# A change to a kernel

A Trainium2 kernel in raw Bass. Each change is traced through the code before it is run; then its result is given, and at the end why.

## The inputs

From the reference program:

~~~python
kernel_name = 'mk_vit_tower_cls_d1_tok_img768_r4_bedf93'
~~~

The reference program's inputs, by name, type and shape:

~~~text
x: float32 [32, 3, 112, 112]
cls_tok: float32 [1, 1, 192]
L0_tok_w0: float32 [12, 3, 3, 3]
L0_tok_s0: float32 [12]
L0_tok_b0: float32 [12]
L0_tok_wdw: float32 [588, 1, 3, 3]
L0_tok_sdw: float32 [588]
L0_tok_bdw: float32 [588]
L0_tok_wpw: float32 [588, 12, 1, 1]
L0_tok_spw: float32 [588]
L0_tok_bpw: float32 [588]
L0_tok_w1: float32 [48, 12, 4, 4]
L0_tok_s1: float32 [48]
L0_tok_b1: float32 [48]
L0_tok_w2: float32 [48, 48, 2, 2]
L0_tok_s2: float32 [48]
L0_tok_b2: float32 [48]
L0_tok_w3: float32 [192, 48, 2, 2]
L0_tok_s3: float32 [192]
L0_tok_b3: float32 [192]
L0_attn_w1: float32 [16, 3]
L0_attn_b1: float32 [16]
L0_attn_w2: float32 [16, 16]
L0_attn_b2: float32 [16]
L0_attn_w3: float32 [192, 16]
L0_attn_b3: float32 [192]
L0_attn_freq: float32 [16]
L0_attn_deltas_abs: float32 [192]
L0_attn_bias: float32 [192]
L0_ffn_ln1_g: float32 [192]
L0_ffn_ln1_b: float32 [192]
L0_ffn_qkv_w: float32 [576, 192]
L0_ffn_proj_w: float32 [192, 192]
L0_ffn_proj_b: float32 [192]
L0_ffn_ln2_g: float32 [192]
L0_ffn_ln2_b: float32 [192]
L0_ffn_gate_w: float32 [8, 192]
L0_ffn_gate_b: float32 [8]
L0_ffn_w1: float32 [8, 768, 192]
L0_ffn_b1: float32 [8, 768]
L0_ffn_w2: float32 [8, 192, 768]
L0_ffn_b2: float32 [8, 192]
~~~

## The kernel

This version passes the check below. Parts that the changes do not touch are left out, as marked.

~~~python
import numpy as np
import concourse.bass as bass
from concourse import mybir
from contextlib import ExitStack
F32 = mybir.dt.float32
F32R = mybir.dt.float32r
U32 = mybir.dt.uint32
ALU = mybir.AluOpType
ACT = mybir.ActivationFunctionType
AX = mybir.AxisListType
B = 32
CI, C1, C2, D = 3, 12, 48, 192
G = 7
RS = 16
HW = RS // 2
NT = 2 * G
KX = 3 * (HW + 4) * CI
MA = C1 * (HW + 2)
MI = C1 * HW
N = B * RS
WR = 4 * MI + 4
TOK = G * G + 1
P2 = 64
PR = P2 + TOK
PT = 2 * TOK
NP = B // 2
DC = D // 2
NH, HD = 12, 16
HH = NH // 2
HID, NE = 768, 8
FC = HID // 128
TT = B * TOK // 128 + 1
TP = TT * 128
LAST = B * TOK - (TT - 1) * 128
GROUPS = [(t[0] * 128, min(len(t) * 128, B * TOK - t[0] * 128), t) for t in (range(0, 4), range(4, 7), range(7, 10), range(10, TT))]
NG = len(GROUPS)
LEAD = 3
KL = 2 * TOK
EPS = 1e-5
MAGIC = 12582912.0
TWO_PI_HI = 6.28125
TWO_PI_LO = 2 * np.pi - 6.28125
PI_MAX = 3.1415925
PK = dict(w0=(0, MA), w1=(120, 4 * 96), w2=(504, 2 * C2), w3=(600, 2 * D), eye=(984, 128), v=(1112, 12), g=(1124, 2 * NE))
PKW = 1140
QK = dict(qkv=(0, 2 * 3 * D), pw=(1152, 2 * D), gate=(1536, 2 * NE), ln=(1552, 8), mask=(1560, HH),
          k3=(1566, 6), t=(1572, TOK), w3=(1622, D), f=(1814, 85))
QKW = 1899
HV = HD + 1
def tower(nc, xtiles, wreg, pack, qpack, rows, ew1, ew2, cls, s3, b3, iota, kd, td, hd, rd, out):
    ctx = ExitStack()
    with ctx:
        def sb(name, shape, dt=F32):
            return ctx.enter_context(nc.sbuf_tensor(name, shape, dt))
        def sem(name):
            return ctx.enter_context(nc.semaphore(name))
# ... lines 57 to 66 left out
        x1 = sb("x1", [PR, D])
        H = sb("H", [PR, NP, D])
# ... lines 69 to 76 left out
        with ExitStack() as now:
            T = now.enter_context(nc.sbuf_tensor("T", [PR, D, TOK], F32))
# ... lines 79 to 82 left out
        with ExitStack() as now:
            def early(name, shape, dt=F32):
                return now.enter_context(nc.sbuf_tensor(name, shape, dt))
# ... lines 86 to 90 left out
            A = early("A", [MA, G, B, RS + 2])
# ... lines 92 to 112 left out
        with ExitStack() as now:
            def middle(name, shape):
                return now.enter_context(nc.sbuf_tensor(name, shape, F32))
            U = middle("U", [PR, D, NP])
# ... lines 117 to 121 left out
            V = middle("V", [PR, NP, NH, HV])
# ... lines 123 to 132 left out
        ps = ctx.enter_context(nc.psum_tensor("ps", [128, 8, 512], F32))
        def pkc(name, r, a=0, b=None):
            o, w = PK[name]
            return pk[0:r, o + a:o + (w if b is None else b)]
        def qkc(name, a=0, b=None, r=96):
            o, w = QK[name]
            return qk[0:r, o + a:o + (w if b is None else b)]
        s_const = sem("s_const")
        s_cls = sem("s_cls")
# ... lines 142 to 158 left out
        s_lc, s_lcv = sem("s_lc"), sem("s_lcv")
        s_z, s_zT, s_xT = sem("s_z"), sem("s_zT"), sem("s_xT")
        s_k, s_v, s_q, s_kb, s_V = (sem(n) for n in ("s_k", "s_v", "s_q", "s_kb", "s_V"))
        s_S, s_mx, s_sub, s_exp = (sem(n) for n in ("s_S", "s_mx", "s_sub", "s_exp"))
        s_PT, s_Pt, s_O, s_ri, s_o1, s_OT, s_oT = (sem(n) for n in ("s_PT", "s_Pt", "s_O", "s_ri", "s_o1", "s_OT", "s_oT"))
        s_pj, s_x1, s_st, s_R, s_z2, s_z2T, s_x2T = (sem(n) for n in
            ("s_pj", "s_x1", "s_st", "s_R", "s_z2", "s_z2T", "s_x2T"))
        s_rd, s_rl = sem("s_rd"), sem("s_rl")
        s_lg, s_lgc, s_d21, s_cwe, s_cw, s_ct, s_cT, s_b2 = (sem(n) for n in
# ... lines 168 to 174 left out
        def stages(i):
            return [not isinstance(i, int) or 0 <= i - j < NP for j in range(5)]
        def chunks_before(step):
            return (step[0] * (2 * NG) + step[1]) * FC
        def tiles_before(step):
            return (step[0] * 2 + step[1] // NG) * TT + GROUPS[step[1] % NG][2][0]
        def expert_of(step):
            return step[0] * 2 + step[1] // NG
        def is_one(step, last):
            return isinstance(step[0], int) and step[0] == 0 and step[1] <= last
        block = ctx.enter_context(nc.Block())
        @block.sync
        def _(sp):
            def load_region(gy, it):
                r = it * G + gy
                sp.dma_start(xin[:, gy], xtiles[bass.ds(r, 1)].rearrange("o p (s n) -> (o p) s n", s=2)).then_inc(s_x[gy], 16)
                sp.dma_start(wr[:, gy], wreg[bass.ds(r, 1)].rearrange("o p n -> (o p) n")).then_inc(s_w[gy], 16)
            def store_tokens(it):
                sp.wait_ge(s_hs, it + 1)
                for g in range(G):
                    sp.dma_start(hd[:, bass.ds(it + 1 + g * G, 1), :],
                                 hs[32 * (g % 4):32 * (g % 4) + B, g // 4, :].rearrange("b (o c) -> b o c", o=1)
                                 ).then_inc(s_hd, 16)
# ... lines 198 to 212 left out
            def next_region(gy, it):
                sp.wait_ge(s_D, it * NT + 2 * gy + 2)
                load_region(gy, it + 1)
            for gy in range(2):
                next_region(gy, 0)
            with sp.Fori(0, G - 2) as it:
                for gy in range(2, G):
                    next_region(gy, it)
# ... lines 221 to 230 left out
            def load_expert(e):
                sp.dma_start(w1f[:, :, :], ew1[bass.ds(e, 1)].rearrange("o p (k n) -> (o p) k n", k=2)).then_inc(s_wf, 16)
                sp.dma_start(w2f[:, :], ew2[bass.ds(e, 1)].rearrange("o p n -> (o p) n")).then_inc(s_wf, 16)
# ... lines 234 to 249 left out
            sp.dma_start(acc[0:LAST, TT - 1, :], rf[full:full + LAST]).then_inc(s_rl, 16)
            with sp.Fori(2, NE) as e:
                sp.wait_ge(s_w2s, e)
                load_expert(e)
# ... lines 254 to 261 left out
        def _(pe):
            mm = nc.tensor.matmul
            def conv0(k, it):
                t = it * NT + k
                gy, half = k % NT // 2, k % 2
                pe.wait_ge(s_xsp, t + 1)
                if k >= 2:
                    pe.wait_ge(s_A, t - 1)
                o = ps[0:MA, k % 2, 0:N]
                mm(o, w0h[:, :], xh[:, k % 2, :], start=True, stop=False)
                mm(o, w0l[:, :], xh[:, k % 2, :], start=False, stop=False)
                mm(o, w0h[:, :], xl[:, k % 2, :], start=False, stop=True).then_inc(s_conv0, 1)
            def depthwise(k, it):
# ... lines 275 to 282 left out
                for w in (wh, wl):
                    for dy in range(3):
                        mm(o, w[:, gy, dy * MI:(dy + 1) * MI], Ah[:, k % 2, :, dy:dy + RS],
                           start=(w is wh and dy == 0), stop=False)
                pe.wait_ge(s_Al, t + 1)
                for dy in range(3):
                    last = mm(o, wh[:, gy, dy * MI:(dy + 1) * MI], Al[:, k % 2, :, dy:dy + RS], start=False, stop=(dy == 2))
                last.then_inc(s_dw, 1)
            def pointwise(k, it):
                t = it * NT + k
                gy = k % NT // 2
                pe.wait_ge(s_B, t + 1)
                if k >= 1:
                    pe.wait_ge(s_C, t)
                o = ps[0:MI, 4, 0:N]
                mm(o, wh[0:MI, gy, 3 * MI:4 * MI], Bh[:, k % 2, :], start=True, stop=False)
                mm(o, wl[0:MI, gy, 3 * MI:4 * MI], Bh[:, k % 2, :], start=False, stop=False)
                pe.wait_ge(s_Bl, t + 1)
                mm(o, wh[0:MI, gy, 3 * MI:4 * MI], Bl[:, k % 2, :], start=False, stop=True).then_inc(s_pw, 1)
            def conv1(k, it):
                t = it * NT + k
                gy, half = k % NT // 2, k % 2
                pe.wait_ge(s_D, t + 1)
                if half == 0 and k >= 4:
                    pe.wait_ge(s_E, it * G + k // 2 - (1 if gy else 0))
                for dy in range(4):
                    last = mm(ps[0:96, 5 + gy % 2, half * 128:half * 128 + 128], pkc("w1", MI, dy * 96, dy * 96 + 96),
                              Dt[:, k % 2, :, dy:RS:4], start=(dy == 0), stop=(dy == 3))
                if half:
                    last.then_inc(s_conv1, 1)
            def conv2(it):
                pe.wait_ge(s_E, (it + 1) * G)
                for half in range(2):
                    for dy in range(2):
                        last = mm(ps[64 * half:64 * half + C2, 7, 0:G * 64], pkc("w2", 96, dy * C2, dy * C2 + C2),
                                  Et[:, :, half].rearrange("p g b (o d) -> p g (b o) d", d=2)[:, :, :, dy],
                                  start=(dy == 0), stop=(dy == 1))
                last.then_inc(s_conv2, 1)
            def conv3(it):
                pe.wait_ge(s_F, it + 1)
                for g, n in ((0, 4), (1, 3)):
                    for dy in range(2):
                        last = mm(ps[0:32 * n, 7, g * D:(g + 1) * D],
                                  Ft[:, 4 * g:4 * g + n, :].rearrange("p g (b d) -> p (g b) d", d=2)[:, :, dy],
                                  pkc("w3", 112, dy * D, dy * D + D), start=(dy == 0), stop=(dy == 1))
                last.then_inc(s_conv3, 1)
# ... lines 329 to 345 left out
            def slot(k, it, more=4):
                if more > 3:
                    conv0(k + 3, it)
                if more > 2:
                    depthwise(k + 2, it)
                if more > 1:
                    pointwise(k + 1, it)
                conv1(k, it)
                if k == NT:
                    conv2(it)
                if k == NT + 1:
                    conv3(it)
            for k in range(LEAD):
                slot(k, 0)
            with pe.Fori(0, G - 1) as it:
                for k in range(LEAD, NT + LEAD):
                    slot(k, it)
# ... lines 363 to 373 left out
                        pe.wait_ge(s_lcv, n - 7)
                    for c in range(32):
                        ch = j * 32 + c
                        last = mm(ps[p * P2:p * P2 + TOK, n % 8, c * NP:(c + 1) * NP], T[p * P2:p * P2 + TOK, ch, :],
                                  U[p * P2:p * P2 + TOK, ch, :], start=True, stop=True)
                    last.then_inc(s_lc, 1)
            pe.wait_ge(s_lcv, 12)
            eye = pkc("eye", PR, 0, PR)
            def scores(i):
                pe.wait_ge(s_q, i + 1)
                pe.wait_ge(s_kb, i + 1)
                for p, m in ((0, P2), (1, TOK)):
                    for h in range(2):
                        last = mm(ps[p * P2:p * P2 + m, 3 + h, 0:HH * TOK], qT[:, h, p * P2:p * P2 + m],
                                  kb[:, h, :, p * P2:p * P2 + TOK], start=True, stop=True)
                last.then_inc(s_S, 1)
            def z_transpose(i):
                pe.wait_ge(s_z, i + 1)
                for h in range(2):
                    last = nc.tensor.transpose(ps[0:DC, 0, h * PR:(h + 1) * PR], z1[:, h * DC:(h + 1) * DC], eye)
                last.then_inc(s_zT, 1)
            def p_transpose(i):
                pe.wait_ge(s_exp, i + 1)
                for b in range(3):
                    for h in range(4):
                        last = nc.tensor.transpose(ps[0:PR, 5 + b, h * PR:(h + 1) * PR], Pb[:, b * 4 + h, :], eye)
                    last.then_inc(s_PT, 1)
            def o_transpose(i):
                pe.wait_ge(s_o1, i + 1)
                for h in range(2):
                    last = nc.tensor.transpose(ps[0:DC, 2, h * PR:(h + 1) * PR], o1[:, h * DC:(h + 1) * DC], eye)
                last.then_inc(s_OT, 1)
            def project(c, bank, at):
                for h in range(2):
                    last = mm(ps[0:DC, bank, at:at + PR], qkc("qkv", h * 3 * D + c * DC, h * 3 * D + (c + 1) * DC),
                              xT[:, h, :], start=(h == 0), stop=(h == 1))
                return last
            def project_k(i):
                pe.wait_ge(s_xT, i + 1)
                project(2, 1, 0)
                project(3, 1, PR).then_inc(s_k, 1)
            def project_qv(i):
                project(0, 2, 0)
                project(1, 2, PR)
                for h in range(2):
                    last = mm(ps[0:PR, 2, 256:256 + D], xT[:, h, :], qkc("qkv", h * 3 * D + 2 * D, (h + 1) * 3 * D),
                              start=(h == 0), stop=(h == 1))
                last.then_inc(s_v, 1)
            def project_out(i):
                for h in range(2):
                    mm(ps[0:PR, 0, 0:D], oT[:, h, :], qkc("pw", h * D, (h + 1) * D), start=(h == 0), stop=False)
                mm(ps[0:PR, 0, 0:D], row[0:1, D + NE:D + NE + PR], row[0:1, 0:D], start=False, stop=True).then_inc(s_pj, 1)
            def attend(i):
                pe.wait_ge(s_V, i + 1)
                pe.wait_ge(s_Pt, 3 * i + 3)
                for h in range(NH):
                    last = mm(ps[0:PR, 5, h * HV:(h + 1) * HV], Pt[:, h, :],
                              V[:, bass.ds(i, 1), h, :].rearrange("p o d -> p (o d)"), start=True, stop=True)
                last.then_inc(s_O, 1)
            def z2_transpose(i):
                pe.wait_ge(s_z2, i + 1)
                for h in range(2):
                    last = nc.tensor.transpose(ps[:, 1, h * PR:(h + 1) * PR], z2[:, h * 128:(h + 1) * 128], eye)
                last.then_inc(s_z2T, 1)
            def tile(i):
                a, b, c, d, e = stages(i)
                if b:
                    scores(i - 1)
                if a:
                    if e:
                        pe.wait_ge(s_x1, i - 3)
                    z_transpose(i)
                if c:
                    if d:
                        pe.wait_ge(s_o1, i - 2)
                    p_transpose(i - 2)
                if d:
                    if b:
                        pe.wait_ge(s_V, i)
                    o_transpose(i - 3)
                if a:
                    if b and e:
                        pe.wait_ge(s_x2T, i - 4)
                    project_k(i)
                if d:
                    pe.wait_ge(s_oT, i - 2)
                if a:
                    project_qv(i)
                if d:
                    if a:
                        pe.wait_ge(s_xT, i + 1)
                    else:
                        pe.wait_ge(s_x1, i - 3)
                    project_out(i - 3)
                if c:
                    attend(i - 2)
                if e:
                    if a:
                        pe.wait_ge(s_kb, i + 1)
                    else:
                        pe.wait_ge(s_x2T, i - 4)
                    z2_transpose(i - 4)
            for i in range(4):
                tile(i)
            with pe.Fori(4, NP) as i:
                tile(i)
            for i in range(NP, NP + 4):
                tile(i)
            pe.wait_ge(s_x2T, NP)
            for i in range(TT):
                o = ps[:, 7, i * NE:(i + 1) * NE]
                mm(o, xA[:, i * 128:(i + 1) * 128], pkc("g", 128, 0, NE), start=True, stop=False)
                mm(o, xB[0:D - 128, i * 128:(i + 1) * 128], pkc("g", D - 128, NE, 2 * NE), start=False, stop=False)
                last = mm(o, row[0:1, D + NE:D + NE + 128], row[0:1, D:D + NE], start=False, stop=True)
            last.then_inc(s_lg, 1)
            def layer1(step):
                g, e = step[1] % NG, step[1] // NG % 2
                t0, nt, _ = GROUPS[g]
                if g == 0:
                    pe.wait_ge(s_w1s, expert_of(step) + 1)
                if is_one(step, NG - 1):
                    pe.wait_ge(s_xs, g + 1)
                c64 = D - 128
                for c in range(FC):
                    n = chunks_before(step) + c
                    if not (is_one(step, 0) and c < 4):
                        pe.wait_ge(s_h, n - 3)
                    o = ps[:, (step[1] * FC + c) % 4, 0:nt]
                    k = slice(c * 128, (c + 1) * 128)
                    x = slice(t0, t0 + nt)
                    mm(o, w1h[:, e, 0, k], xAh[:, x], start=True, stop=False)
                    mm(o, w1h[:, e, 0, k], xAl[:, x], start=False, stop=False)
                    mm(o, w1l[:, e, 0, k], xAh[:, x], start=False, stop=False)
                    mm(o, w1h[:, e, 1, k], xBs[:, x], start=False, stop=False)
                    mm(o, w1l[0:c64, e, 1, k], xBs[0:c64, x], start=False, stop=True).then_inc(s_l1, 1)
            def layer2(step):
                e = step[1] // NG
                _, nt, tiles = GROUPS[step[1] % NG]
                pe.wait_ge(s_w2s, expert_of(step) + 1)
                pe.wait_ge(s_lo, chunks_before(step) + FC)
                if not is_one(step, 0):
                    pe.wait_ge(s_acc, tiles_before(step))
                for j, i in enumerate(tiles):
                    p = 128 if i < TT - 1 else LAST
                    for c in range(FC):
                        t = slice(j * 128, j * 128 + p)
                        a, b = hh[:, step[1] % 2, c, t], hl[:, step[1] % 2, c, t]
                        mm(ps[0:p, 4 + j, 0:2 * D], a, w2s[:, e, c].rearrange("p s n -> p (s n)"),
                           start=(c == 0), stop=False, skip_group_check=True)
                        last = mm(ps[0:p, 4 + j, 0:D], b, w2s[:, e, c, 0], start=False, stop=(c == FC - 1),
                                  skip_group_check=True)
                    last.then_inc(s_l2, 1)
            layer1((0, 0))
            pe.wait_ge(s_cw, 1)
            for i in range(TT):
                nc.tensor.transpose(ps[0:NE, 4 + i // 4, (i % 4) * 128:(i % 4 + 1) * 128], cw[:, i, :], pkc("eye", 128)
                                    ).then_inc(s_ct, 1)
            pe.wait_ge(s_cT, 4)
            for i in range(TT):
                p = 128 if i < TT - 1 else LAST
                if i >= 4:
                    pe.wait_ge(s_b2, i - 3)
                mm(ps[0:p, 4 + i % 4, 0:D], cT[:, i * 128:i * 128 + p], b2e[:, :], start=True, stop=True).then_inc(s_acc0, 1)
            def experts(ep, last):
                for s in range(2 * NG):
                    if not (last and s + 1 == 2 * NG):
                        layer1((ep, s + 1))
                    if is_one((ep, s), 0):
                        pe.wait_ge(s_b2, TT)
                    layer2((ep, s))
            experts(0, False)
            with pe.Fori(1, NE // 2 - 1) as ep:
                experts(ep, False)
            experts(NE // 2 - 1, True)
        @block.scalar
        def _(act):
            fn = nc.scalar.activation
            def gelu_conv0(k, it):
                half = k % 2
                act.wait_ge(s_conv0, it * NT + k + 1)
                for o in (Ah[:, k % 2], A[:, k % G]):
                    last = fn(o[:, :, 1:1 + RS], ps[0:MA, k % 2, 0:N].rearrange("p (b r) -> p b r", b=B), ACT.Gelu,
                              scale=pkc("v", MA, 2 * half, 2 * half + 1), bias=pkc("v", MA, 2 * half + 1, 2 * half + 2))
                last.then_inc(s_A, 1)
            def gelu_dw(k, it):
                gy = k % NT // 2
                act.wait_ge(s_dw, it * NT + k + 1)
                for o in (Bh, Bt):
                    last = fn(o[:, k % 2, :], ps[0:MI, 2 + k % 2, 0:N], ACT.Gelu, scale=wr[0:MI, gy, 4 * MI:4 * MI + 1],
                              bias=wr[0:MI, gy, 4 * MI + 1:4 * MI + 2])
                last.then_inc(s_B, 1)
            def gelu_region(k, it):
                gy = k % NT // 2
                act.wait_ge(s_C, it * NT + k + 1)
                fn(Dt[:, k % 2], Ct[:, k % 2, :].rearrange("p (b r) -> p b r", b=B), ACT.Gelu,
                   bias=wr[0:MI, gy, 4 * MI + 3:4 * MI + 4]).then_inc(s_D, 1)
            def gelu_conv1(gy, it):
                act.wait_ge(s_conv1, it * G + gy + 1)
                fn(Et[:, gy % G], ps[0:96, 5 + gy % G % 2, 0:256].rearrange("p (s b o) -> p s b o", s=2, b=B), ACT.Gelu,
                   scale=pkc("v", 96, 4, 5), bias=pkc("v", 96, 5, 6)).then_inc(s_E, 1)
            def gelu_conv2(it):
                act.wait_ge(s_conv2, it + 1)
                for half in range(2):
                    p = slice(64 * half, 64 * half + C2)
                    last = fn(Ft[p, :, :], ps[p, 7, 0:G * 64].rearrange("p (g n) -> p g n", g=G), ACT.Gelu,
                              scale=pk[p, PK["v"][0] + 6:PK["v"][0] + 7], bias=pk[p, PK["v"][0] + 7:PK["v"][0] + 8])
                last.then_inc(s_F, 1)
            act.wait_ge(s_fdve, 6)
            fn(fa[:, 5, :], fa[:, 3, :], ACT.Sin).then_inc(s_fact, 1)
            gelu_conv0(0, 0)
            gelu_conv0(1, 0)
            act.wait_ge(s_fdve, 12)
            fn(fa[:, 4, :], fa[:, 3, :], ACT.Sin).then_inc(s_fact, 1)
            for h in range(2):
                last = fn(kt[:, 1, h, :], qkc("t"), ACT.Exp, scale=kt[:, 0, 0, h:h + 1])
            last.then_inc(s_fact, 1)
            gelu_dw(0, 0)
            gelu_conv0(2, 0)
            gelu_dw(1, 0)
            def slot(k, it, more=4):
                if k % 2 == 0 and k >= 2:
                    gelu_conv1(k // 2 - 1, it)
                if k == NT + 1:
                    gelu_conv2(it)
                if more > 3:
                    gelu_conv0(k + 3, it)
                gelu_region(k, it)
                if more > 2:
                    gelu_dw(k + 2, it)
            for k in range(LEAD):
                slot(k, 0)
            with act.Fori(0, G - 1) as it:
                for k in range(LEAD, NT + LEAD):
                    slot(k, it)
            for k in range(LEAD, NT):
                slot(k, G - 1, NT - k)
            gelu_conv1(G - 1, G - 1)
            gelu_conv2(G - 1)
            act.wait_ge(s_pb0, 2)
            def xT_copy(i):
                act.wait_ge(s_zT, i + 1)
                for h in range(2):
                    last = fn(xT[:, h, :], ps[0:DC, 0, h * PR:(h + 1) * PR], ACT.Identity,
                              scale=qkc("ln", h, h + 1), bias=qkc("ln", 2 + h, 3 + h))
                last.then_inc(s_xT, 1)
            def pt_copy(i):
                for b in range(3):
                    act.wait_ge(s_PT, 3 * i + b + 1)
                    fn(Pt[:, b * 4:b * 4 + 4, :], ps[0:PR, 5 + b, 0:4 * PR].rearrange("p (h n) -> p h n", h=4),
                       ACT.Copy).then_inc(s_Pt, 1)
            def oT_copy(i):
                act.wait_ge(s_OT, i + 1)
                fn(oT[:, :, :], ps[0:DC, 2, 0:2 * PR].rearrange("p (h n) -> p h n", h=2), ACT.Copy).then_inc(s_oT, 1)
            def q_copy(i):
                act.wait_ge(s_v, i + 1)
                if not (isinstance(i, int) and i == 0):
                    act.wait_ge(s_S, i)
                fn(qT[:, :, :], ps[0:DC, 2, 0:2 * PR].rearrange("p (h n) -> p h n", h=2), ACT.Copy).then_inc(s_q, 1)
            def v_copy(i):
                fn(V[:, bass.ds(i, 1), :, 0:HD].rearrange("p o h d -> p (o h) d"),
                   ps[0:PR, 2, 256:256 + D].rearrange("p (h d) -> p h d", h=NH), ACT.Copy).then_inc(s_V, 1)
            def exps(i):
                act.wait_ge(s_sub, i + 1)
                for p in range(2):
                    r = slice(p * P2, p * P2 + TOK)
                    last = fn(Pb[r, :, r], Sc[r, :, :], ACT.Exp, scale=HD ** -0.5)
                last.then_inc(s_exp, 1)
            def x2T_copy(i):
                act.wait_ge(s_z2T, i + 1)
                for h, x in enumerate((xA, xB)):
                    src = ps[:, 1, h * PR:h * PR + 2 * P2].rearrange("p (q t) -> p q t", q=2)[:, :, 0:TOK]
                    last = fn(x[:, bass.ds(i * PT, PT)].rearrange("p (q t) -> p q t", q=2), src, ACT.Identity,
                              scale=pkc("v", 128, 8 + h, 9 + h), bias=pkc("v", 128, 10 + h, 11 + h))
                last.then_inc(s_x2T, 1)
            def tile(i):
                a, b, c, d, e = stages(i)
                if a:
                    xT_copy(i)
                if c:
                    pt_copy(i - 2)
                if d:
                    oT_copy(i - 3)
                if a:
                    q_copy(i)
                    v_copy(i)
                if b:
                    exps(i - 1)
                if e:
                    x2T_copy(i - 4)
            for i in range(4):
                tile(i)
            with act.Fori(4, NP) as i:
                tile(i)
            for i in range(NP, NP + 4):
                tile(i)
            act.wait_ge(s_d21, 1)
            fn(sc[:, :, 1], sc[:, :, 0], ACT.Exp).then_inc(s_cwe, 1)
            def hidden(step):
                nt = GROUPS[step[1] % NG][1]
                e = step[1] // NG
                for c in range(FC):
                    n = chunks_before(step) + c
                    act.wait_ge(s_l1, n + 1)
                    if c == 0 and not is_one(step, 1):
                        back = len(GROUPS[(step[1] - 1) % NG][2])
                        act.wait_ge(s_l2, tiles_before(step) - back)
                    if not (is_one(step, 0) and c < 2):
                        act.wait_ge(s_lo, n - 1)
                    for o in (hh[:, step[1] % 2, c, 0:nt], hf[:, c % 2, 0:nt]):
                        last = fn(o, ps[:, (step[1] * FC + c) % 4, 0:nt], ACT.Gelu, bias=b1s[:, e, c:c + 1])
                    last.then_inc(s_h, 1)
            def experts(ep):
                for s in range(2 * NG):
                    hidden((ep, s))
            experts(0)
            with act.Fori(1, NE // 2) as ep:
                experts(ep)
        @block.gpsimd
        def _(pool):
            gp = nc.gpsimd
            gp.memset(nhalf[:, :], -0.5).then_inc(s_kt, 1)
            pool.wait_ge(s_kt, 1)
            def split_weights(gy, it):
                pool.wait_ge(s_w[gy], (it + 1) * 16)
                gp.tensor_tensor(junk[:, :], nhalf[0:1, 0:1], nhalf[0:1, 0:1], ALU.add)
                gp.tensor_copy(wh[:, gy, :], wr[:, gy, 0:4 * MI]).then_inc(s_ph, 1)
                pool.wait_ge(s_ph, it * G + gy + 1)
                gp.tensor_tensor(wl[:, gy, :], wr[:, gy, 0:4 * MI], wh[:, gy, :].bitcast(F32), ALU.subtract).then_inc(s_ws, 1)
            for gy in range(G):
                split_weights(gy, 0)
            pool.wait_ge(s_kd, 16)
            with pool.Fori(0, TOK) as s:
                pool.dma_start(td[bass.ds(s, 1)], kd[:, bass.ds(TOK - 1 - s, TOK)].rearrange("c (o t) -> o c t", o=1)
                               ).then_inc(s_td, 16)
            with pool.Fori(1, G) as it:
                for gy in range(G):
                    split_weights(gy, it)
            pool.wait_ge(s_td, 16 * TOK)
            for p in range(2):
                pool.dma_start(T[p * P2:p * P2 + TOK, :, :], td).then_inc(s_T, 16)
            pool.wait_ge(s_hs, G)
            gp.memset(V[:, :, :, HD:HV], 1.0)
            gp.memset(Pb[:, :, :], 0.0).then_inc(s_pb0, 1)
            pool.wait_ge(s_pb0, 1)
            gp.memset(Pb[P2 // 2:P2, :, 0:1], 1.0).then_inc(s_pb0, 1)
            pool.wait_ge(s_pb0, 2)
            def split_expert(e, half):
                gp.tensor_tensor(junk[:, :], nhalf[0:1, 0:1], nhalf[0:1, 0:1], ALU.add)
                k = 3 * e
                gp.tensor_copy(w1h[:, half], w1f[:, :, :]).then_inc(s_ph2, 1)
                gp.tensor_copy(b1s[:, half, :], w2f[:, FC * D:FC * D + FC]).then_inc(s_ph2, 1)
                gp.tensor_copy(w2s[:, half, :, 0], w2f[:, 0:FC * D].rearrange("p (c n) -> p c n", c=FC)).then_inc(s_ph2, 1)
                pool.wait_ge(s_ph2, k + 3)
                gp.tensor_tensor(w1l[:, half], w1f[:, :, :], w1h[:, half].bitcast(F32), ALU.subtract).then_inc(s_w1s, 1)
                gp.tensor_tensor(w2s[:, half, :, 1], w2f[:, 0:FC * D].rearrange("p (c n) -> p c n", c=FC),
                                  w2s[:, half, :, 0].bitcast(F32), ALU.subtract).then_inc(s_w2s, 1)
            for n in range(3):
                if n == 1:
                    pool.wait_ge(s_wf, 32)
                    split_expert(0, 0)
# ... lines 734 to 736 left out
            split_expert(1, 1)
            with pool.Fori(0, NP) as i:
                pool.wait_ge(s_st, 3 * i + 3)
                nc.gpsimd.tensor_tensor(st2[:, 9:10], st2[:, 8:9], nhalf[:, 0:1], ALU.pow).then_inc(s_pow, 1)
                pool.wait_ge(s_x1, i + 1)
                nc.gpsimd.tensor_tensor(H[:, bass.ds(i, 1), :], H[:, bass.ds(i, 1), :],
                                        x1[:, :].unsqueeze(1), ALU.add).then_inc(s_R, 1)
            with pool.Fori(1, NE // 2) as ep:
                for half in range(2):
                    e = ep * 2 + half
# ... lines 747 to 750 left out
        def _(dve):
            ve = nc.vector
            chain = [0, 0]
            def link(ins):
                chain[1] += 1
                ins.then_inc(s_ch, 1)
                dve.wait_ge(s_ch, chain[0] + chain[1])
# ... lines 758 to 770 left out
            def mark(ins):
                done[0] += 1
                ins.then_inc(s_fdve, 1)
                dve.wait_ge(s_fdve, done[0])
            def filter_sine(layer):
                dve.wait_ge(s_fpe, layer + 1)
                mark(ve.tensor_scalar(fa[:, 0, :], ps[0:16, 7, 64 * layer:64 * layer + TOK],
                                      qkc("f", 82 + 2 * layer, 83 + 2 * layer, 16),
                                      qkc("f", 83, 84, 16), ALU.add, ALU.mult))
                mark(ve.tensor_scalar(fa[:, 1, :], fa[:, 0, :], float(1 / (2 * np.pi)), MAGIC, ALU.mult, ALU.add))
                mark(ve.tensor_scalar(fa[:, 1, :], fa[:, 1, :], MAGIC, None, ALU.subtract))
                mark(ve.scalar_tensor_tensor(fa[:, 2, :], fa[:, 1, :], -TWO_PI_HI, fa[:, 0, :], ALU.mult, ALU.add))
                mark(ve.scalar_tensor_tensor(fa[:, 0, :], fa[:, 1, :], -TWO_PI_LO, fa[:, 2, :], ALU.mult, ALU.add))
                mark(ve.tensor_scalar(fa[:, 3, :], fa[:, 0, :], PI_MAX, -PI_MAX, ALU.min, ALU.max))
            def split_input(k, it):
                gy, half = k % NT // 2, k % 2
                t = it * NT + k
                if half == 0:
                    dve.wait_ge(s_x[gy], (it + k // NT + 1) * 16)
                if k >= 2:
                    dve.wait_ge(s_conv0, t - 1)
                link(ve.tensor_copy(xh[:, k % 2, :], xin[:, gy, half, :]))
                ve.tensor_tensor(xl[:, k % 2, :], xin[:, gy, half, :], xh[:, k % 2, :].bitcast(F32), ALU.subtract
                                 ).then_inc(s_xsp, 1)
            def split_conv0(k, it):
                dve.wait_ge(s_A, it * NT + k + 1)
                ve.tensor_tensor(Al[:, k % 2, :, 1:1 + RS], A[:, k % G, :, 1:1 + RS], Ah[:, k % 2, :, 1:1 + RS].bitcast(F32),
                                 ALU.subtract).then_inc(s_Al, 1)
            def split_dw(k, it):
                dve.wait_ge(s_B, it * NT + k + 1)
                ve.tensor_tensor(Bl[:, k % 2, :], Bt[:, k % 2, :], Bh[:, k % 2, :].bitcast(F32), ALU.subtract).then_inc(s_Bl, 1)
            def add_input(k, it):
                dve.wait_ge(s_pw, it * NT + k + 1)
                gy = k % NT // 2
                ve.scalar_tensor_tensor(Ct[:, k % 2, :].rearrange("p (b r) -> p b r", b=B),
                                        ps[0:MI, 4, 0:N].rearrange("p (b r) -> p b r", b=B),
                                        wr[0:MI, gy, 4 * MI + 2:4 * MI + 3], A[0:MI, k % G, :, 1:1 + RS],
                                        ALU.mult, ALU.add).then_inc(s_C, 1)
            def tokens(it):
                dve.wait_ge(s_conv3, it + 1)
                for g, n in ((0, 128), (1, 96)):
                    last = ve.tensor_tensor(hs[0:n, g, :], ps[0:n, 7, g * D:(g + 1) * D], s3bc[0:n, :], ALU.mult)
                link(last)
                for g, n in ((0, 128), (1, 96)):
                    last = ve.tensor_tensor(hs[0:n, g, :], hs[0:n, g, :], b3bc[0:n, :], ALU.add)
                last.then_inc(s_hs, 1)
# ... lines 817 to 836 left out
            def slot(k, it, more=5):
                if k == NT + 2:
                    tokens(it)
                if more > 1:
                    split_dw(k + 1, it)
                if more > 4:
                    split_input(k + 4, it)
                if more > 3:
                    split_conv0(k + 3, it)
                if more > 1:
                    add_input(k + 1, it)
            for k in range(LEAD):
                slot(k, 0)
            before = chain[1]
            with dve.Fori(0, G - 1) as it:
                chain[0], chain[1] = it * (NT + 1) + before, 0
                for k in range(LEAD, NT + LEAD):
# ... lines 854 to 873 left out
            for j in range(D // 32):
                for p in range(2):
                    n = 2 * j + p
                    dve.wait_ge(s_lc, n + 1)
                    r = slice(p * P2, p * P2 + TOK)
                    ve.tensor_tensor(H[r, :, j * 32:(j + 1) * 32], ps[r, n % 8, :].rearrange("p (c i) -> p i c", c=32),
                                     H[r, :, j * 32:(j + 1) * 32], ALU.add).then_inc(s_lcv, 1)
            dve.wait_ge(s_lcv, 12)
            ve.memset(xA[:, B * TOK:TP], 0.0)
            ve.memset(xB[:, B * TOK:TP], 0.0)
            for i in range(NP):
                last = ve.bn_stats(st[:, i, :], H[:, i, :])
            link(last)
            for i in range(NP):
                last = ve.bn_aggr(mv[:, i, :], st[:, i, :])
            link(last)
            ve.tensor_scalar(va[:, :], mv[:, :, 1], EPS, None, ALU.add).then_inc(s_va, 1)
            dve.wait_ge(s_rs, 2)
            for i in range(NP):
                last = ve.tensor_scalar(X1[:, i, :], H[:, i, :], mv[:, i, 0:1], rs[:, i:i + 1], ALU.subtract, ALU.mult)
            link(last)
            for i in range(NP):
                last = ve.bn_stats(st[:, i, :], X1[:, i, :])
            link(last)
            for i in range(NP):
                last = ve.bn_aggr(mv[:, i, :], st[:, i, :])
            link(last)
            ve.tensor_scalar(va[:, :], mv[:, :, 1], EPS, None, ALU.add).then_inc(s_va, 1)
            dve.wait_ge(s_rs, 3)
            def z_norm(i):
                if not (isinstance(i, int) and i == 0):
                    dve.wait_ge(s_zT, i)
                ve.tensor_scalar(z1[:, :].unsqueeze(1), X1[:, bass.ds(i, 1), :],
                                 mv[:, bass.ds(i, 1), 0:1].rearrange("p o n -> p (o n)"),
                                 rs[:, bass.ds(i, 1)], ALU.subtract, ALU.mult).then_inc(s_z, 1)
            def softmax_top(i):
                dve.wait_ge(s_S, i + 1)
                S = ps[0:PR, 3:5, 0:HH * TOK].rearrange("p h (k m) -> p h k m", k=HH)
                m = mx[:, :].rearrange("p (h k) -> p h k", h=2)
                ve.tensor_reduce(m, S, AX.X, ALU.max).then_inc(s_mx, 1)
                dve.wait_ge(s_mx, i + 1)
                if not (isinstance(i, int) and i == 0):
                    dve.wait_ge(s_exp, i)
                for h in range(2):
                    last = ve.tensor_tensor(Sc[:, h * HH:(h + 1) * HH, :], S[:, h],
                                            m[:, h].unsqueeze(2).to_broadcast([PR, HH, TOK]), ALU.subtract)
                last.then_inc(s_sub, 1)
            def k_blocks(i):
                dve.wait_ge(s_k, i + 1)
                for h in range(2):
                    last = ve.tensor_tensor(kb[:, h], ps[0:DC, 1, h * PR:(h + 1) * PR].unsqueeze(1).to_broadcast([DC, HH, PR]),
                                            qkc("mask").unsqueeze(2).to_broadcast([DC, HH, PR]), ALU.mult)
                last.then_inc(s_kb, 1)
            def o_norm(i):
                dve.wait_ge(s_O, i + 1)
                o = ps[0:PR, 5, 0:NH * HV].rearrange("p (h d) -> p h d", h=NH)
                ve.reciprocal(ri[:, :].unsqueeze(2), o[:, :, HD:HV]).then_inc(s_ri, 1)
                dve.wait_ge(s_ri, i + 1)
                if not (isinstance(i, int) and i == 0):
                    dve.wait_ge(s_OT, i)
                ve.tensor_tensor(o1[:, :].rearrange("p (h d) -> p h d", h=NH), o[:, :, 0:HD],
                                 ri[:, :].unsqueeze(2).to_broadcast([PR, NH, HD]), ALU.mult).then_inc(s_o1, 1)
            def add_attention(i):
                dve.wait_ge(s_pj, i + 1)
                if not (isinstance(i, int) and i == 0):
                    dve.wait_ge(s_R, i)
                ve.tensor_tensor(x1[:, :].unsqueeze(1), ps[0:PR, 0, 0:D].unsqueeze(1), X1[:, bass.ds(i, 1), :],
                                 ALU.add).then_inc(s_x1, 1)
                dve.wait_ge(s_x1, i + 1)
                ve.bn_stats(st2[:, 0:6], x1[:, :]).then_inc(s_st, 1)
                dve.wait_ge(s_st, 3 * i + 1)
                ve.memset(st2[:, 10:11], 0.0)
                ve.bn_aggr(st2[:, 6:8], st2[:, 0:6]).then_inc(s_st, 1)
                dve.wait_ge(s_st, 3 * i + 2)
                ve.tensor_scalar(st2[:, 8:9], st2[:, 7:8], EPS, None, ALU.add).then_inc(s_st, 1)
                dve.wait_ge(s_pow, i + 1)
                if not (isinstance(i, int) and i == 0):
                    dve.wait_ge(s_z2T, i)
                ve.tensor_scalar(z2[:, D:256], x1[:, 128:D], st2[:, 6:7], st2[:, 9:10], ALU.subtract, ALU.mult)
                ve.tensor_scalar(z2[:, 0:D], x1[:, :], st2[:, 6:7], st2[:, 9:10], ALU.subtract, ALU.mult).then_inc(s_z2, 1)
            def tile(i):
                a, b, c, d, e = stages(i)
                if a:
                    z_norm(i)
                if b:
                    softmax_top(i - 1)
                if a:
                    k_blocks(i)
                if d:
                    add_attention(i - 3)
                if c:
                    o_norm(i - 2)
            for i in range(4):
                tile(i)
            with dve.Fori(4, NP) as i:
                tile(i)
            for i in range(NP, NP + 4):
                tile(i)
            def split_group(g):
                t0, nt, _ = GROUPS[g]
                t = slice(t0, t0 + nt)
                ve.tensor_copy(xAh[:, t], xA[:, t])
                link(ve.tensor_copy(xBs[:, t], xB[:, t]))
                ve.tensor_tensor(xAl[:, t], xA[:, t], xAh[:, t].bitcast(F32), ALU.subtract)
                ve.tensor_tensor(xBs[D - 128:, t], xB[D - 128:, t], xBs[D - 128:, t].bitcast(F32), ALU.subtract).then_inc(s_xs, 1)
            dve.wait_ge(s_x2T, NP)
            split_group(0)
            dve.wait_ge(s_lg, 1)
            ve.tensor_copy(lg[:, :, :], ps[:, 7, 0:TT * NE].rearrange("p (i e) -> p i e", i=TT)).then_inc(s_lgc, 1)
            dve.wait_ge(s_lgc, 1)
            for i in range(TT):
                last = ve.max(m8[:, i, :], lg[:, i, :])
            link(last)
            ve.tensor_tensor(sc[:, :, 0], m8[:, :, 1], m8[:, :, 0], ALU.subtract).then_inc(s_d21, 1)
            for i in range(TT):
                last = ve.max_index(i8[:, i, :], m8[:, i, :], lg[:, i, :])
            link(last)
            link(ve.tensor_copy(f8[:, :, :], i8[:, :, 0:2]))
            for r in range(2):
                last = ve.tensor_tensor(oh[:, r], iot[:, :].unsqueeze(1).to_broadcast([128, TT, NE]),
                                        f8[:, :, r:r + 1].to_broadcast([128, TT, NE]), ALU.is_equal)
            link(last)
            dve.wait_ge(s_cwe, 1)
            link(ve.tensor_scalar(sc[:, :, 0], sc[:, :, 1], 1.0, None, ALU.add))
            link(ve.reciprocal(sc[:, :, 2], sc[:, :, 0]))
            link(ve.tensor_tensor(sc[:, :, 3], sc[:, :, 1], sc[:, :, 2], ALU.mult))
            for r in range(2):
                last = ve.tensor_tensor(oh[:, r], oh[:, r], sc[:, :, 2 + r:3 + r].to_broadcast([128, TT, NE]), ALU.mult)
            link(last)
            ve.tensor_tensor(cw[:, :, :], oh[:, 0], oh[:, 1], ALU.add).then_inc(s_cw, 1)
            dve.wait_ge(s_cw, 1)
            for q in range(4):
                n = min(4, TT - 4 * q)
                dve.wait_ge(s_ct, 4 * q + n)
                ve.tensor_copy(cT[:, 512 * q:512 * q + n * 128], ps[0:NE, 4 + q, 0:n * 128]).then_inc(s_cT, 1)
            split_group(1)
            dve.wait_ge(s_rl, 32)
            for i in range(TT):
                p = 128 if i < TT - 1 else LAST
                dve.wait_ge(s_acc0, i + 1)
                ve.tensor_tensor(acc[0:p, i, :], ps[0:p, 4 + i % 4, 0:D], acc[0:p, i, :], ALU.add).then_inc(s_b2, 1)
            dve.wait_ge(s_b2, TT)
            def hidden_low(step):
                nt = GROUPS[step[1] % NG][1]
                for c in range(FC):
                    dve.wait_ge(s_h, chunks_before(step) + c + 1)
                    h = step[1] % 2
                    ve.tensor_tensor(hl[:, h, c, 0:nt], hf[:, c % 2, 0:nt], hh[:, h, c, 0:nt].bitcast(F32), ALU.subtract
                                     ).then_inc(s_lo, 1)
            def add_outputs(step):
                tiles = GROUPS[step[1] % NG][2]
                for j, i in enumerate(tiles):
                    p = 128 if i < TT - 1 else LAST
                    n = tiles_before(step) + j
                    dve.wait_ge(s_l2, n + 1)
                    if not is_one(step, NG - 1):
                        dve.wait_ge(s_acc, n - TT + 1)
                    ve.scalar_tensor_tensor(acc[0:p, i, :], ps[0:p, 4 + j, 0:D], cw[0:p, i, bass.ds(expert_of(step), 1)],
                                            acc[0:p, i, :], ALU.mult, ALU.add).then_inc(s_half, 1)
                for j, i in enumerate(tiles):
                    p = 128 if i < TT - 1 else LAST
                    n = tiles_before(step) + j
                    dve.wait_ge(s_half, n + 1)
# ... lines 1037 to 1041 left out
            def experts(ep, last):
                for s in range(2 * NG):
                    if not (last and s + 1 == 2 * NG):
                        hidden_low((ep, (s + 1)))
                    add_outputs((ep, s))
            experts(0, False)
            with dve.Fori(1, NE // 2 - 1) as ep:
                experts(ep, False)
            experts(NE // 2 - 1, True)
def lay_out(a):
# ... lines 1052 to 1065 left out
    def rowof(j, c):
        return c * HW + j - 1 if 1 <= j <= HW else MI + (C1 if j else 0) + c
    wdw = np.asarray(a[t + "wdw"]).reshape(G, G, C1, 3, 3)
    wpw = np.asarray(a[t + "wpw"]).reshape(G, G, C1, C1)
# ... lines 1070 to 1113 left out
    for k, name in enumerate(("ln2_g", "ln2_b")):
        g = np.asarray(a[m + name])
        pack[:, v + 8 + 2 * k] = g[0:128]
        pack[:, v + 9 + 2 * k] = np.tile(g[128:], 2)
# ... lines 1118 to 1121 left out
    def put(name, v, at=0):
        v = np.asarray(v)
        o = QK[name][0] + at
        qp[0:v.shape[0], o:o + v.shape[1]] = v
# ... lines 1126 to 1136 left out
    put("t", np.tile(pos, (DC, 1)))
# ... lines 1138 to 1150 left out
    ew1 = np.concatenate([w1t[:, 0:128], np.tile(w1t[:, 128:], (1, 2, 1))], axis=2)
# ... lines 1152 to 1154 left out
    return dict(xh=xh, wreg=wreg, pack=pack, qpack=qp, rows=rows, ew1=ew1, ew2=ew2,
                cls=np.asarray(a["cls_tok"]).reshape(1, 1, D), s3=np.asarray(a[t + "s3"]).reshape(1, D),
                b3=np.asarray(a[t + "b3"]).reshape(1, D), iota=np.tile(np.arange(NE, dtype=f), (128, 1)))
def kernel(**inputs):
    import concourse.bacc as bacc
    from concourse.bass_utils import run_bass_kernel_spmd
    nc = bacc.Bacc("TRN2", target_bir_lowering=False, num_devices=1)
    arrays, args = {}, []
    for name, v in lay_out(inputs).items():
        v = np.ascontiguousarray(v)
        arrays["in_" + name] = v
        args.append(nc.dram_tensor("in_" + name, v.shape, mybir.dt.from_np(v.dtype), kind="ExternalInput").ap())
    for name, shape in (("kd", (D, KL)), ("td", (TOK, D, TOK)), ("hd", (B, TOK, D)), ("rd", (B, TOK, D))):
        args.append(nc.dram_tensor(name, shape, F32, kind="Internal").ap())
    args.append(nc.dram_tensor("out", (B, TOK, D), F32, kind="ExternalOutput").ap())
# ... lines 1170 to 1172 left out
~~~

## The check

Each version is built for the chip and then run in the instruction-level simulator with its race detector on. The run must end, and the outputs must be finite and agree with the reference within bounds. A version can fail by a data race, a semaphore race, a deadlock, NaN or inf, wrong values, a read of memory that it has not written, or a refusal by the build. The simulator fills memory that was never written with NaN and refuses most reads of bytes that still belong to an earlier tile.

## Change 1, to the kernel above

~~~diff
--- before.py
+++ after.py
@@ -437,22 +437,24 @@
                 last.then_inc(s_z2T, 1)
             def tile(i):
                 a, b, c, d, e = stages(i)
-                if b:
-                    scores(i - 1)
+                if c:
+                    if d:
+                        pe.wait_ge(s_o1, i - 2)
+                    p_transpose(i - 2)
                 if a:
                     if e:
                         pe.wait_ge(s_x1, i - 3)
                     z_transpose(i)
-                if c:
-                    if d:
-                        pe.wait_ge(s_o1, i - 2)
-                    p_transpose(i - 2)
+                if b:
+                    scores(i - 1)
                 if d:
                     if b:
                         pe.wait_ge(s_V, i)
                     o_transpose(i - 3)
+                if c:
+                    attend(i - 2)
                 if a:
-                    if b and e:
+                    if not isinstance(i, int) or i >= 5:
                         pe.wait_ge(s_x2T, i - 4)
                     project_k(i)
                 if d:
@@ -460,24 +462,21 @@
                 if a:
                     project_qv(i)
                 if d:
-                    if a:
-                        pe.wait_ge(s_xT, i + 1)
-                    else:
+                    if not a and e:
                         pe.wait_ge(s_x1, i - 3)
                     project_out(i - 3)
-                if c:
-                    attend(i - 2)
                 if e:
                     if a:
                         pe.wait_ge(s_kb, i + 1)
-                    else:
+                    elif i >= 5:
                         pe.wait_ge(s_x2T, i - 4)
                     z2_transpose(i - 4)
-            for i in range(4):
+            for i in range(5):
                 tile(i)
-            with pe.Fori(4, NP) as i:
-                tile(i)
-            for i in range(NP, NP + 4):
+            with pe.Fori(2, NP // 2 - 1) as j:
+                tile(j * 2 + 1)
+                tile(j * 2 + 2)
+            for i in range(NP - 1, NP + 4):
                 tile(i)
             pe.wait_ge(s_x2T, NP)
             for i in range(TT):
@@ -626,8 +625,6 @@
                 fn(oT[:, :, :], ps[0:DC, 2, 0:2 * PR].rearrange("p (h n) -> p h n", h=2), ACT.Copy).then_inc(s_oT, 1)
             def q_copy(i):
                 act.wait_ge(s_v, i + 1)
-                if not (isinstance(i, int) and i == 0):
-                    act.wait_ge(s_S, i)
                 fn(qT[:, :, :], ps[0:DC, 2, 0:2 * PR].rearrange("p (h n) -> p h n", h=2), ACT.Copy).then_inc(s_q, 1)
             def v_copy(i):
                 fn(V[:, bass.ds(i, 1), :, 0:HD].rearrange("p o h d -> p (o h) d"),
@@ -647,24 +644,25 @@
                 last.then_inc(s_x2T, 1)
             def tile(i):
                 a, b, c, d, e = stages(i)
+                if c:
+                    pt_copy(i - 2)
                 if a:
                     xT_copy(i)
-                if c:
-                    pt_copy(i - 2)
                 if d:
                     oT_copy(i - 3)
+                if b:
+                    exps(i - 1)
                 if a:
                     q_copy(i)
                     v_copy(i)
-                if b:
-                    exps(i - 1)
                 if e:
                     x2T_copy(i - 4)
-            for i in range(4):
+            for i in range(5):
                 tile(i)
-            with act.Fori(4, NP) as i:
-                tile(i)
-            for i in range(NP, NP + 4):
+            with act.Fori(2, NP // 2 - 1) as j:
+                tile(j * 2 + 1)
+                tile(j * 2 + 2)
+            for i in range(NP - 1, NP + 4):
                 tile(i)
             act.wait_ge(s_d21, 1)
             fn(sc[:, :, 1], sc[:, :, 0], ACT.Exp).then_inc(s_cwe, 1)
@@ -953,21 +951,23 @@
                 ve.tensor_scalar(z2[:, 0:D], x1[:, :], st2[:, 6:7], st2[:, 9:10], ALU.subtract, ALU.mult).then_inc(s_z2, 1)
             def tile(i):
                 a, b, c, d, e = stages(i)
-                if a:
-                    z_norm(i)
+                if e:
+                    add_attention(i - 4)
                 if b:
                     softmax_top(i - 1)
+                if a and not (isinstance(i, int) and i + 1 == NP):
+                    z_norm(i + 1)
+                if c:
+                    o_norm(i - 2)
                 if a:
                     k_blocks(i)
-                if d:
-                    add_attention(i - 3)
-                if c:
-                    o_norm(i - 2)
-            for i in range(4):
+            z_norm(0)
+            for i in range(5):
                 tile(i)
-            with dve.Fori(4, NP) as i:
-                tile(i)
-            for i in range(NP, NP + 4):
+            with dve.Fori(2, NP // 2 - 1) as j:
+                tile(j * 2 + 1)
+                tile(j * 2 + 2)
+            for i in range(NP - 1, NP + 4):
                 tile(i)
             def split_group(g):
                 t0, nt, _ = GROUPS[g]
~~~

### Trace

1. The diff in order.
- PE `tile`: the new order is p_transpose(i-2), z_transpose(i), scores(i-1), o_transpose(i-3), attend(i-2), project_k(i), project_qv(i), project_out(i-3), z2_transpose(i-4). Banks 0 to 7; Pt, kb, qT, xT, oT.
- PE waits: the s_x2T guard before project_k is rewritten; s_xT before project_out goes; s_x1 there now needs `not a and e`; the tail s_x2T wait needs `i >= 5`.
- PE, ACT and DVE loops: tiles 0..4 static, `Fori(2, NP // 2 - 1)` with two tiles per trip, then static 15..19.
- ACT: `act.wait_ge(s_S, i)` leaves q_copy; pt_copy precedes xT_copy; exps precedes q_copy.
- DVE: add_attention moves one tile later, as add_attention(i-4); z_norm runs one tile ahead; o_norm precedes k_blocks.

2. Loop counts. NP = 16, so j = 2..6 and the looped tiles are 5, 6, ..., 13, 14. With static 0..4 and 15..19, each of 0..19 runs once. z_norm(0) is outside, tile i issues z_norm(i+1), tile 14 issues z_norm(15), and tile 15 skips 16 through `i + 1 == NP`. `stages` gives all True for a symbolic i, correct for 5..14. Indices stay in range: `bass.ds` reaches 15 in z_norm and 10 in add_attention and x2T_copy. Add_attention(0) falls in static tile 4, so its int test for the first trip holds; symbolic tile 5 asks s_R >= 1. The tile-5 guard asks s_x2T >= 1.

3. Can the engines block each other? Take tile 8.
- PE p_transpose(6) needs s_exp 7 and s_o1 6, from exps(6) and o_norm(5) in tile 7.
- z_transpose(8) needs s_x1 5, from add_attention(4) at the head of DVE tile 8; that needs s_pj 5 from project_out(4), PE tile 7. Its later s_z2T 4 wait is met by z2_transpose(3), also PE tile 7. s_z 9 comes from z_norm(8), DVE tile 7.
- scores(7) needs s_q 8 and s_kb 8, tile 7. softmax_top(7) follows add_attention(4) and needs only s_S 8 and s_exp 7.
- attend(6) needs s_Pt 21 from pt_copy(6), first on ACT. project_k(8) needs s_x2T 4 (x2T_copy(3), ACT tile 7) and s_xT 9.
- o_norm(6) gets s_O from attend(6), which precedes project_k, so k_blocks(8) behind it is not trapped. z2_transpose(4) needs s_kb 9 and s_z2 5; both arrive.
- ACT exps(7) needs s_sub 8, whose scores(7) precede project_qv(8). No cycle. First trips (tile 1: scores(0), then project_k(1)) and tile 19 (add_attention(15), z2_transpose(15), x2T_copy(15)) also run through.

4. Does dropping s_S from q_copy expose qT? The reader scores(i-1) precedes project_qv(i) on PE, and q_copy waits `s_v, i + 1`. The Trainium skill on TensorE says matmuls complete in program order, so that increment covers the scores read. exps(i-1) before it has additionally passed softmax, hence s_S.

5. Bank 0. z_transpose(i) overwrites project_out(i-4); `pe.wait_ge(s_x1, i - 3)` covers add_attention(i-4). project_out(i-3) must follow xT_copy(i): project_k(i) already executes `pe.wait_ge(s_xT, i + 1)`, so the removed wait repeated it. For 16..18 there is no z_transpose; s_x1 >= 13, 14, 15 protects the earlier read.

6. Bank 1. project_k(i) follows x2T_copy(i-5) through s_x2T >= i-4, and k_blocks(i-1) through s_kb >= i in scores(i-1). z2_transpose(i-4) waits s_kb i+1; at 16..19 it waits s_x2T >= 12..15. At tile 4 there is no preceding x2T_copy. kb itself: k_blocks(i) waits s_k, behind scores(i-1) on PE.

7. Bank 2. o_transpose(i-3) waits s_V i; project_qv(i) follows s_oT i-2. In tiles 1 and 2 neither exists: what protects v_copy(0) and v_copy(1)? s_xT i+1 comes from xT_copy(i), behind v_copy(i-1) in ACT's FIFO, and project_k waits for it. At 17 and 18 tile 16 has already observed s_V 16.

8. Banks 3 and 4. scores(i-1) waits s_kb i; k_blocks(i-1) still follows softmax_top(i-2) in DVE tile i-1, so the previous read is covered.

9. Banks 5 to 7, Pb, Pt. p_transpose(i-2) waits s_o1 i-2, past o_norm(i-3); attend(i-2) waits s_Pt 3(i-2)+3, past all three copies. exps(i-1) overwrites Pb after pt_copy(i-2) has waited for s_PT on every bank of p_transpose(i-2). pt_copy(i-2) overwrites Pt after a transpose issued behind attend(i-3) on PE.

10. z1, xT, oT, o1. z_norm(i+1) waits s_zT i+1. xT_copy(i) follows z_transpose(i), behind project_qv(i-1). oT_copy(i-3) follows o_transpose(i-3), behind project_out(i-4). o_norm(i-2) waits s_OT i-2.

11. x1 on DVE, with the new neighbours. add_attention(n) reads x1 last in its z2 writes; the next call overwrites it after s_pj and s_R, neither of which covers those reads. In tiles up to 17, softmax's s_mx wait or o_norm's s_ri wait lies between. Tile 18 holds only add_attention(14) and tile 19 add_attention(15), now adjacent: project_out(15) waits s_x1 >= 15, which fires before z2(14). So can the x1 write overtake the z2 read? Both are on VectorE, and the Trainium skill on the Vector engine says the next op does not start until the pipe empties; its warning concerns read-after-write visibility, while this is write-after-read. Order holds on the engine, leaving only the question whether the detector honours it. st2[:, 6:8] is rewritten only after s_x1 16, a later completion of the same engine.

12. After the tiles. PE's s_x2T 16 wait implies z2_transpose(15) and so add_attention(15); banks 0 to 7 are free for gates and layer1. Pool waits s_st, s_x1 and increments s_pow, s_R in the same sequence per i. Partly omitted kernel and layout lines are not touched by the diff.

13. Weighing. No cycle, missing count, new buffer or new operand form appeared. The riskiest access is the overwrite of x1 by add_attention(15) directly after z2(14), closed by VectorE's own order. Next is qT, closed by `act.wait_ge(s_v, i + 1)`. The forecast is a pass, with a data-race report as the residual risk.

Verdict before the run: it passes the check (chance of passing: 79 in 100).

### Result

The version failed with a data race.

~~~text
RaceCondition: Single-core race (core 0)
WRITE(x1) without proper synchronization with prior op READ(x1) which is DVE instruction #921, but this WRITE is only synchronized with DVE instructions through #919.
Prior Instruction I-6656 : DVE TensorScalarPtr out=[dt.float32@z2_set:[[256, 114], [1, 192]]] in=[dt.float32@x1_set:[[192, 114], [1, 192]], dt.float32@st2_set+6:[[12, 114], [1, 1]], dt.float32@st2_set+9:[[12, 114], [1, 1]]] op0=AluOpType.subtract reverse0=False op1=AluOpType.mult reverse1=False apply_transpose=False is_tensor_scalar_addr=False is_scalar_tensor_tensor=False is_tensor_tensor_scan=False negate_second_output=False  update:S[s_z2]++1
Current Instruction I-6659 : DVE TensorTensor wait:S[s_R]>=15 out=[dt.float32@x1_set:[[192, 114], [1, 192]]] in=[dt.float32@ps_set:[[4096, 114], [1, 192]], dt.float32@X1_set+2880:[[3072, 114], [1, 192]]] op=AluOpType.add  update:S[s_x1]++1
~~~

## Trying a fix

Step 11 found this pair and excused it: READ #921, `x1` inside z2(14) raising `s_z2`, against the `x1` WRITE of add_attention(15), whose `s_R` >= 15 reaches DVE only through #919. A repair can make that write wait for `s_z2` >= i; it also covers the `st2` reads.

~~~diff
--- before.py
+++ after.py
@@ -936,4 +936,5 @@
                 if not (isinstance(i, int) and i == 0):
                     dve.wait_ge(s_R, i)
+                    dve.wait_ge(s_z2, i)
                 ve.tensor_tensor(x1[:, :].unsqueeze(1), ps[0:PR, 0, 0:D].unsqueeze(1), X1[:, bass.ds(i, 1), :],
                                  ALU.add).then_inc(s_x1, 1)
~~~

`s_z2` reaches i when the last z2 write of call i-1 completes, so both of its `x1` reads precede the overwrite. The increment stands earlier in VectorE's program and needs only `s_z2T` i-1, so no cycle arises, and call 0 skips the wait. The remaining risk is a second race hidden behind this one; the pairs on `ri`, `mx`, `kb` and the PSUM banks recount as covered, so a pass is likely. Chance of passing: 90 in 100.

The patched version passed the check.

The run confirms that the race on `x1` is gone and that no other fault shows; the patched version was not run on a chip. The patch cures the fault and keeps the whole change. Up to call 14 the wait repeats an order already present; only at call 15 does it add one. The forecast's "needs only `s_z2T` i-1" is false: that increment also stands behind `dve.wait_ge(s_pow, i + 1)`.

## Why change 1 failed

The rule, from the message, is that an overwrite on VectorE of what an earlier VectorE instruction reads needs a wait that covers the read or an explicit drain; queue order alone does not count. In the passing kernel, tile 17 ran add_attention(14) and then o_norm(15), whose `dve.wait_ge(s_ri, i + 1)` lay before the next call. Harm on a chip is not shown by this run: the staleness that the Trainium skill on the Vector engine reports as measured is that of a read after a write, while this pair is a write after a read.

The trace in hindsight. Step 11 noted that `s_pj` and `s_R` cover neither read, then closed the question with "Order holds on the engine". It assumed that the pipeline flush orders an overwrite after an earlier read, although it left open whether the detector honours that.

The cited sentence also has a limit that the step omitted: the Vector engine page adds that a next op which is not held starts earlier. By that page's model this write is likely not held, since z2, its inputs and the `x1` write all start in quadrant 0.

The printed code gave further warning: it places a wait even between dependent DVE neighbours, such as `dve.wait_ge(s_ri, i + 1)`, and the only printed wait on `s_z2` was on PE. Step 13 then ranked this pair as the riskiest and still forecast a pass.

To carry over. When a software pipeline is reordered, list the drain tiles and check that every single-buffered tile overwritten by the next call has a semaphore path from its last read, same engine included (there an explicit engine drain after the read serves too), because calls separated by other waits in the steady state can become adjacent there.
